# A change to a kernel

A Trainium2 kernel in Tile for eight cores. Each change is traced through the code before it is run; then its result is given, and at the end why.

## The inputs

From the reference program:

~~~python
kernel_name = 'mk_hybrid_d1_jaxref_r8_1bcb6a'
~~~

The reference program's inputs, by name, type and shape, before any split over the cores:

~~~text
L0_attn_a_hidden_states: bfloat16 [4, 512, 256]
L0_attn_a_Wq: bfloat16 [256, 256]
L0_attn_a_bq: bfloat16 [256]
L0_attn_a_Wk: bfloat16 [256, 256]
L0_attn_a_bk: bfloat16 [256]
L0_attn_a_Wv: bfloat16 [256, 256]
L0_attn_a_bv: bfloat16 [256]
L0_attn_a_Wo: bfloat16 [256, 256]
L0_attn_a_bo: bfloat16 [256]
L0_attn_a_latent_keys: bfloat16 [64, 256]
L0_attn_b_Wq: bfloat16 [256, 256]
L0_attn_b_Wk: bfloat16 [256, 256]
L0_attn_b_Wv: bfloat16 [256, 256]
L0_attn_b_Wo: bfloat16 [256, 256]
L0_attn_b_Wg1: bfloat16 [8, 256]
L0_attn_b_Wg2: bfloat16 [256, 8]
L0_attn_b_o_norm_weight: bfloat16 [8]
L0_ffn_Wsh_up: bfloat16 [2, 256, 128]
L0_ffn_Wsh_down: bfloat16 [2, 128, 256]
L0_ffn_Wrt_up: bfloat16 [16, 256, 128]
L0_ffn_Wrt_down: bfloat16 [16, 128, 256]
L0_ffn_W_router: bfloat16 [256, 16]
~~~

## The kernel

This version passes the check below.

~~~python
import math
import numpy as np
import ml_dtypes
import concourse.bass as bass
from concourse import mybir
from concourse.replica_groups import get_cc_xor_peer_info
F32 = mybir.dt.float32
BF16 = mybir.dt.bfloat16
F16 = mybir.dt.float16
ALU = mybir.AluOpType
ACTF = mybir.ActivationFunctionType
AX = mybir.AxisListType
BIG = 1e30
MASK16 = 60000.0
SAFE = 28.0
N_EXP = 16
N_PE = 3
PTW = 768
OFF_A, OFF_B = 64, 576
Q_LO = (0, 64, 128, 192)
def input_shard_spec():
    return {"L0_attn_a_hidden_states": (("core_a", "core_b"), None, None)}
def _parity_tables():
    inv = 1.0 / 10000.0 ** (np.arange(0, 8, 2, dtype=np.float32) / np.float32(8))
    fut = np.zeros((2, 128, 2, 128), np.float32)
    rot = np.zeros((2, 128, 6, 16), np.float32)
    r = np.arange(128)
    def cs(chunk):
        pos = (chunk * 32 + r % 32).astype(np.float32)
        f = pos[:, None] * inv[None, :].astype(np.float32)
        c, s = np.cos(f), np.sin(f)
        return np.concatenate([c, c, -s, s], 1)
    for p in range(2):
        for t in range(2):
            chunk = 2 * (4 * t + r // 32) + p
            rot[p, :, t] = cs(chunk) * np.float32(1.0 / math.sqrt(8))
            for n in range(16):
                b, w = n // 4, n % 4
                kc = 2 * (2 * b + w % 2) + (p if w < 2 else 1 - p)
                fut[p, n, t] = np.where(kc == chunk, BIG, np.where(kc > chunk, -BIG, 0.0))
        for b in range(4):
            w = r // 32
            rot[p, :, 2 + b] = cs(2 * (2 * b + w % 2) + np.where(w < 2, p, 1 - p))
    return fut.reshape(2, 128, 256).astype(ml_dtypes.bfloat16), rot.reshape(2, 128, 96).astype(np.float16)
def _const_tables():
    r = np.arange(128)
    ident = np.eye(128, dtype=np.float32)
    tri = np.where(np.arange(64)[None, :] >= (r % 64)[:, None], 3.0e38, 0.0)
    ind = (r[:, None] // 32 == np.arange(4)[None, :]) / 32.0
    m8 = (r[:, None] // 16 == np.arange(8)[None, :]) * 1.0
    m16 = (r[:, None] // 8 == np.arange(16)[None, :]) * 1.0
    kc = np.zeros((128, 4, 24), np.float32)
    for b in range(4):
        kc[r, b, 4 * b + r // 32] = -MASK16
        kc[:, b, 16] = 256.0
    e0 = np.zeros((128, 128), np.float32)
    e0[0] = 1.0
    rsc = np.where((r % 32 >= 8) & (r % 32 < 24), MASK16, 1.0).astype(np.float32)[:, None]
    t16 = np.concatenate([ident, ind, kc.reshape(128, 96), e0], 1).astype(np.float16)
    pick = (r[:, None] == (np.arange(256) % 16)[None, :]) * 1.0
    tb = np.concatenate([ident, tri, m8, m16, pick], 1).astype(ml_dtypes.bfloat16)
    causal = np.zeros((128, 2, 512), np.float32)
    for t in range(2):
        for q in range(128):
            i = 4 * t + q // 32
            c0 = 128 * (i // 2) + 32 * (i % 2)
            causal[q, t, c0 + q % 32 + 1:c0 + 32] = -BIG
    return t16, tb, rsc, causal.astype(ml_dtypes.bfloat16)
def kernel(tc, ins, outs):
    from contextlib import ExitStack
    nc = tc.nc
    with ExitStack() as es:
        _body(tc, nc, ins, outs[0], es)
def _body(tc, nc, ins, out, es):
    V, S, G, T = nc.vector, nc.scalar, nc.gpsimd, nc.tensor
    W = {k.replace("L0_", ""): v for k, v in ins.items()}
    cpool = es.enter_context(tc.sbuf_pool(name="const", bufs=1))
    wpool = es.enter_context(tc.sbuf_pool(name="work", bufs=2))
    spool = es.enter_context(tc.sbuf_pool(name="small", bufs=4))
    mpool = es.enter_context(tc.sbuf_pool(name="mid", bufs=4))
    psum = es.enter_context(tc.psum_pool(name="psum", bufs=6))
    pacc = es.enter_context(tc.psum_pool(name="pacc", bufs=1))
    ET = mybir.EngineType
    def ct(shape, dt=BF16, name=None):
        return cpool.tile(shape, dt, name=name)
    def ps(shape, dt=F32, name="ps"):
        return psum.tile(shape, dt, tag="ps", name=name)
    prep_n = [0]
    def ps2(shape, dt=F32, name="psp"):
        prep_n[0] ^= 1
        return pacc.tile(shape, dt, tag=f"acc{prep_n[0]}", name=name)
    xown = ct([128, 2, 256], F16, name="xown")
    xpar = ct([128, 2, 256], F16, name="xpar")
    xkv = ct([128, 2, 4, 2, 64], F16, name="xkv")
    gath = [nc.dram_tensor(f"gathered{t}", [4, 256, 256], BF16) for t in range(2)]
    gview = [g.rearrange("b (i q s) d -> b q i s d", i=4, q=2, s=32) for g in gath]
    rank = nc.sync.snap(nc.sync.partition_id())
    par = nc.sync.snap(rank % 2)
    xin = ct([128, 2, 256], name="xin")
    xsrc = W["attn_a_hidden_states"][0].rearrange("(t i q s) d -> q t i s d", t=2, i=4, q=2, s=32)
    for t in range(2):
        nc.sync.dma_start(
            out=xin[:, t, :],
            in_=xsrc[bass.ds(par, 1), t].rearrange("q i s d -> (q i) s d"),
        )
    t16_np, tb_np, rsc_np, causal_np = _const_tables()
    fut_np, rot_np = _parity_tables()
    tb_d = nc.inline_tensor(tb_np, name="const_bf16")
    t16_d = nc.inline_tensor(t16_np, name="const_f16")
    rsc_d = nc.inline_tensor(rsc_np, name="const_f32")
    fut_d = nc.inline_tensor(fut_np, name="future_tables")
    rot_d = nc.inline_tensor(rot_np, name="rope_tables")
    tb = ct([128, tb_np.shape[1]], name="tb")
    t16 = ct([128, t16_np.shape[1]], F16, name="t16")
    rsc = ct([128, 1], F32, name="rsc")
    fut = ct([128, 2, 128], name="fut")
    rot = ct([128, 96], F16, name="rot")
    lat = ct([64, 256], name="lat")
    ident, tri, m8, m16, pick = tb[:, 0:128], tb[:, 128:192], tb[:, 192:200], tb[:, 200:216], tb[:, 216:472]
    ident16, ind = t16[:, 0:128], t16[:, 128:132]
    kconst = t16[:, 132:228].rearrange("p (b c) -> p b c", b=4)
    e0 = t16[:, 228:356]
    def load2(name, eng):
        t = ct([128, 2, 256], name="w_" + name)
        eng.dma_start(out=t[:], in_=W[name].rearrange("(t p) f -> p t f", p=128))
        return t
    nc.scalar.dma_start(out=tb[:], in_=tb_d[:])
    nc.scalar.dma_start(out=lat[:], in_=W["attn_a_latent_keys"][:, :])
    wq_a = load2("attn_a_Wq", nc.scalar)
    wo_a = load2("attn_a_Wo", nc.scalar)
    nc.sync.dma_start(out=t16[:], in_=t16_d[:])
    bqv = ct([128, 2, 2], name="bqv")
    nc.sync.dma_start(out=bqv[:, 0, :], in_=W["attn_a_bq"].rearrange("(t p) -> p t", p=128))
    wv_a = load2("attn_a_Wv", nc.sync)
    nc.sync.dma_start(out=bqv[:, 1, :], in_=W["attn_a_bv"].rearrange("(t p) -> p t", p=128))
    bo = ct([1, 256], name="bo")
    nc.sync.dma_start(out=bo[:], in_=W["attn_a_bo"].rearrange("(o f) -> o f", o=1))
    wr = ct([128, 2, 16], name="wr")
    nc.sync.dma_start(out=wr[:], in_=W["ffn_W_router"].rearrange("(p k) e -> p k e", k=2))
    wup = ct([128, 18, 2, 128], name="wup")
    wdn = ct([128, 18, 256], name="wdn")
    nc.sync.dma_start(out=wup[:, 0:2], in_=W["ffn_Wsh_up"].rearrange("e (p k) d -> p e k d", k=2))
    nc.sync.dma_start(out=wdn[:, 0:2], in_=W["ffn_Wsh_down"].rearrange("e p h -> p e h"))
    wq_b = load2("attn_b_Wq", nc.sync)
    wk_b = load2("attn_b_Wk", nc.sync)
    wv_b = load2("attn_b_Wv", nc.sync)
    wo_b = load2("attn_b_Wo", nc.sync)
    wg1 = ct([8, 256], name="wg1")
    nc.sync.dma_start(out=wg1[:], in_=W["attn_b_Wg1"][:, :])
    wg2 = ct([128, 2, 8], name="wg2")
    nc.sync.dma_start(out=wg2[:], in_=W["attn_b_Wg2"].rearrange("(t p) r -> p t r", p=128))
    for q in range(2):
        sl = slice(8 * q, 8 * q + 8)
        nc.sync.dma_start(out=wup[:, 2 + 8 * q:10 + 8 * q], in_=W["ffn_Wrt_up"][sl].rearrange("e (p k) d -> p e k d", k=2))
        nc.sync.dma_start(out=wdn[:, 2 + 8 * q:10 + 8 * q], in_=W["ffn_Wrt_down"][sl].rearrange("e p h -> p e h"))
    nc.sync.dma_start(out=rsc[:], in_=rsc_d[:])
    nc.sync.dma_start(out=fut[:], in_=fut_d[bass.ds(par, 1)].rearrange("q p (t c) -> (q p) t c", t=2))
    nc.sync.dma_start(out=rot[:], in_=rot_d[bass.ds(par, 1)].rearrange("q p f -> (q p) f"))
    causal_d = nc.inline_tensor(causal_np, name="causal_table")
    causal = ct([128, 2, 512], name="causal")
    nc.sync.dma_start(out=causal[:], in_=causal_d[:])
    onorm = ct([128, 8], name="onorm")
    nc.sync.dma_start(out=onorm[:], in_=W["attn_b_o_norm_weight"][:].partition_broadcast(128))
    cc = es.enter_context(tc.collective(replica_groups=[list(range(8))], shared_outs=[xpar[:], gath[0][:], gath[1][:]], sems=3))
    es.enter_context(tc.manual_schedule(engines={ET.PE, ET.Activation, ET.DVE, ET.Pool}))
    mhalf = ct([128, 16], F32, name="mhalf")
    V.memset(mhalf[:], -0.5)
    rows = ct([128, 256], F16, name="rows")
    V.memset(rows[:], 0.0)
    gpad = ct([128, 2, 128], F16, name="gpad")
    V.memset(gpad[:], 0.0)
    Vt = ct([128, 4, 32, 9], name="Vt")
    V.memset(Vt[:, :, :, 8:9], 1.0)
    dummy = ct([128, 1], F32, name="dummy")
    def kslice(ap, k):
        return ap.rearrange("p (c k) -> p k c", k=2)[:, k]
    def tcols(t):
        return slice(t * 128, (t + 1) * 128)
    class LN:
        def __init__(self, src, t):
            self.src, self.t = src[:, t], t
        def bn(self):
            st = spool.tile([128, 6], F32, name="st")
            self.mv = spool.tile([128, 2], F32, name="mv")
            V.bn_stats(out=st[:], in_=self.src)
            self.st = st
        def fin(self):
            V.bn_aggr(out=self.mv[:], in_=self.st[:])
            self.rs = spool.tile([128, 1], F32, name="rs")
            V.tensor_scalar(out=self.rs[:], in0=self.mv[:, 1:2], scalar1=1e-5, scalar2=None, op0=ALU.add)
            G.tensor_tensor(out=self.rs[:], in0=self.rs[:], in1=mhalf[:, 0:1], op=ALU.pow)
        def stats(self):
            self.bn()
            self.fin()
        def norm(self):
            self.xn = wpool.tile([128, 256], F16, name="xn")
            V.tensor_scalar(
                out=self.xn[:], in0=self.src, scalar1=self.mv[:, 0:1], scalar2=self.rs[:], op0=ALU.subtract, op1=ALU.mult
            )
        def transpose(self):
            self.px = ps([128, 2, 128], F16)
            for k in range(2):
                T.transpose(self.px[:, k], kslice(self.xn[:], k), ident16)
        def put(self, dst):
            self.transpose()
            V.tensor_copy(out=dst, in_=self.px[:])
        def rest(self, dst):
            self.norm()
            self.put(dst)
    S.activation(dummy[:], mhalf[:, 0:1], ACTF.Exp)
    pt = ps([128, 2, 64], BF16)
    for j in range(2):
        T.transpose(pt[:, j], lat[:, j * 128:(j + 1) * 128], ident[0:64, 0:64])
    latT = ct([128, 2, 64], name="latT")
    V.tensor_copy(out=latT[:], in_=pt[:])
    latbd = ct([128, 2, 8, 64], name="latbd")
    for j in range(2):
        (V, G)[j].tensor_tensor(
            out=latbd[:, j],
            in0=latT[:, j].unsqueeze(1).to_broadcast([128, 8, 64]),
            in1=m8.unsqueeze(2).to_broadcast([128, 8, 64]),
            op=ALU.mult,
        )
    x1 = ct([128, 2, 256], F32, name="x1")
    xnT = ct([128, 2, 256], F16, name="xnT1")
    ln = [LN(xin, t) for t in range(2)]
    ln[0].stats()
    amat = ct([128, 2, 1024], F16, name="amat")
    for j in range(2):
        for k in range(2):
            pa = ps([128, 512])
            T.matmul(pa[:], lhsT=kslice(wq_a[:, j], k), rhs=latbd[:, j], start=True, stop=True)
            S.activation(amat[:, k, j * 512:(j + 1) * 512], pa[:], ACTF.Copy, scale=0.25)
    def transpose_w(w, strided):
        pw = ps2([128, 2, 256], BF16)
        for a in range(2):
            for o in range(2):
                src = kslice(w[:, o], a) if strided else w[:, o, a * 128:(a + 1) * 128]
                T.transpose(pw[:, a, o * 128:(o + 1) * 128], src, ident)
        return pw
    pwo = transpose_w(wo_a, False)
    woTa = ct([128, 2, 256], name="woTa")
    S.copy(out=woTa[:], in_=pwo[:])
    bqb = ct([128, 2, 128], name="bqb")
    V.tensor_scalar(
        out=bqb[:], in0=bqv[:, 0, :].unsqueeze(2).to_broadcast([128, 2, 128]), scalar1=0.25, scalar2=None, op0=ALU.mult
    )
    ln[0].rest(xnT[:, :, tcols(0)])
    ln[1].stats()
    ln[1].norm()
    w01 = [ct([128, 16, 64], F16, name=f"w01_{t}") for t in range(2)]
    exs = [ct([128, 16, 64], F16, name=f"ex_{t}") for t in range(2)]
    units = [(t, hh) for t in range(2) for hh in range(2)]
    pls, v8s, d4s, rcs = {}, {}, {}, {}
    def logits(t, hh):
        pl = pls[t, hh] = ps([128, 8, 64])
        for k in range(2):
            T.matmul(pl[:], lhsT=xnT[:, k, tcols(t)], rhs=amat[:, k, hh * 512:(hh + 1) * 512], start=(k == 0), stop=False)
        T.matmul(pl[:], lhsT=bqb[:, hh], rhs=latbd[:, hh], start=False, stop=True)
    def maxes(t, hh):
        pl = pls[t, hh]
        v8 = v8s[t, hh] = ct([128, 8, 8], F32, name=f"v8_{t}{hh}")
        for h in range(8):
            V.max(out=v8[:, h], in_=pl[:, h])
        nm = d4s[t, hh, 0] = ct([128, 8], F32, name=f"nm_{t}{hh}")
        V.tensor_scalar(out=nm[:], in0=v8[:, :, 0], scalar1=-1.0, scalar2=None, op0=ALU.mult)
        d4 = d4s[t, hh] = ct([128, 8, 4], F32, name=f"d4_{t}{hh}")
        V.tensor_tensor(out=d4[:], in0=v8[:, :, 0:4], in1=v8[:, :, 0:1].to_broadcast([128, 8, 4]), op=ALU.subtract)
    def exps(t, hh):
        d4, nm = d4s[t, hh], d4s[t, hh, 0]
        S.activation(d4[:], d4[:], ACTF.Exp)
        for h in range(8):
            S.activation(exs[t][:, hh * 8 + h], pls[t, hh][:, h], ACTF.Exp, bias=nm[:, h:h + 1])
    def mask(t, hh):
        hsl = slice(hh * 8, hh * 8 + 8)
        V.tensor_tensor(
            out=w01[t][:, hsl], in0=pls[t, hh][:], in1=v8s[t, hh][:, :, 3:4].to_broadcast([128, 8, 64]), op=ALU.is_ge
        )
        s4 = spool.tile([128, 8], F32, name="s4")
        rc = spool.tile([128, 8], F16, name="rc")
        V.tensor_reduce(out=s4[:], in_=d4s[t, hh][:], axis=AX.X, op=ALU.add)
        with nc.allow_low_precision("softmax weights are kept in fp16"):
            V.reciprocal(out=rc[:], in_=s4[:])
        G.tensor_tensor(
            out=w01[t][:, hsl], in0=w01[t][:, hsl], in1=rc[:].unsqueeze(2).to_broadcast([128, 8, 64]), op=ALU.mult
        )
    def weigh(t, hh):
        hsl = slice(hh * 8, hh * 8 + 8)
        V.tensor_tensor(out=exs[t][:, hsl], in0=exs[t][:, hsl], in1=w01[t][:, hsl], op=ALU.mult)
    wTs = [ct([128, 8, 128], F16, name=f"wT{t}") for t in range(2)]
    def wtrans(t, q):
        pq = ps([128, 4, 128], F16)
        for u in range(4):
            T.transpose(pq[:, u], exs[t][:, (4 * q + u) * 2:(4 * q + u) * 2 + 2, :], ident16)
        return pq
    def wcopy(t, q, pq):
        (S.copy if q == 0 else V.tensor_copy)(out=wTs[t][:, 4 * q:4 * q + 4], in_=pq[:])
    bmat = ct([128, 8, 256], F16, name="bmat")
    cmat = ct([128, 2, 256], F16, name="cmat")
    pos = {}
    def attn_out(t, q):
        if q == 0:
            pos[t] = ps([128, 256])
            for k in range(2):
                T.matmul(pos[t][:], lhsT=xnT[:, k, tcols(t)], rhs=cmat[:, k], start=(k == 0), stop=False)
            T.matmul(pos[t][:], lhsT=e0, rhs=rows[:], start=False, stop=False)
        for kt in range(4 * q, 4 * q + 4):
            T.matmul(pos[t][:], lhsT=wTs[t][:, kt], rhs=bmat[:, kt], start=False, stop=(kt == 7))
        if q:
            V.tensor_tensor(out=x1[:, t], in0=pos[t][:], in1=xin[:, t], op=ALU.add)
    def bpart(kk):
        pb = ps2([128, 2, 256])
        for u in range(2):
            kt = 2 * kk + u
            T.matmul(
                pb[:, u], lhsT=latbd[:, kt // 4, (kt % 4) * 2:(kt % 4) * 2 + 2, :], rhs=woTa[:, kt // 4],
                start=True, stop=True,
            )
        S.copy(out=bmat[:, 2 * kk:2 * kk + 2], in_=pb[:])
    wqg = ct([128, 2, 512], name="wqg")
    wkv = ct([128, 2, 512], name="wkv")
    woTb = ct([128, 2, 256], name="woTb")
    wg2T = ct([8, 256], name="wg2T")
    def prep(w, strided, dst):
        pw = transpose_w(w, strided)
        S.copy(out=dst, in_=pw[:])
    def gate_weights():
        pg = ps2([8, 256], BF16)
        for o in range(2):
            T.transpose(pg[:, o * 128:(o + 1) * 128], wg2[:, o], ident)
        S.copy(out=wg2T[:], in_=pg[:])
        pg2 = ps2([128, 2, 256])
        for k in range(2):
            T.matmul(pg2[:, k], lhsT=kslice(wg1[:], k), rhs=wg2T[:], start=True, stop=True)
        S.copy(out=wqg[:, :, 256:512], in_=pg2[:])
    Qt = ct([128, 2, 32, 32], F16, name="Qt")
    Kt = ct([128, 4, 32, 32], F16, name="Kt")
    PT = ct([128, 32, PTW], name="PT")
    sel = ct([128, 2 * N_PE, 128], F16, name="sel")
    def warm(n):
        if n:
            pw = ps([128, 512], name="warm")
            for _ in range(n):
                T.matmul(pw[:, 0:256], lhsT=ident, rhs=wup[:, 2], start=True, stop=True)
    logits(0, 0)
    ln[1].transpose()
    bpart(0)
    bpart(1)
    logits(0, 1)
    maxes(0, 0)
    exps(0, 0)
    V.tensor_copy(out=xnT[:, :, tcols(1)], in_=ln[1].px[:])
    bpart(2)
    bpart(3)
    logits(1, 0)
    maxes(0, 1)
    exps(0, 1)
    logits(1, 1)
    pcm = ps2([128, 2, 256])
    for k in range(2):
        for j in range(2):
            T.matmul(pcm[:, k], lhsT=kslice(wv_a[:, j], k), rhs=woTa[:, j], start=(j == 0), stop=(j == 1))
    S.copy(out=cmat[:], in_=pcm[:])
    pbr = ps2([1, 256])
    for j in range(2):
        T.matmul(pbr[:], lhsT=bqv[:, 1, j:j + 1], rhs=woTa[:, j], start=(j == 0), stop=(j == 1))
    mask(0, 0)
    maxes(1, 0)
    exps(1, 0)
    mask(0, 1)
    weigh(0, 0)
    pq = wtrans(0, 0)
    wcopy(0, 0, pq)
    maxes(1, 1)
    exps(1, 1)
    S.activation(dummy[:], exs[1][:, 15, 0:1], ACTF.Gelu)
    V.tensor_tensor(out=rows[0:1], in0=pbr[:], in1=bo[:], op=ALU.add)
    weigh(0, 1)
    pq = wtrans(0, 1)
    mask(1, 0)
    wcopy(0, 1, pq)
    attn_out(0, 0)
    mask(1, 1)
    weigh(1, 0)
    attn_out(0, 1)
    pq = wtrans(1, 0)
    wcopy(1, 0, pq)
    prep(wq_b, True, wqg[:, :, 0:256])
    ln = [LN(x1, t) for t in range(2)]
    weigh(1, 1)
    pq = wtrans(1, 1)
    wcopy(1, 1, pq)
    ln[0].stats()
    prep(wk_b, True, wkv[:, :, 0:256])
    attn_out(1, 0)
    attn_out(1, 1)
    G.tensor_copy(out=sel[:], in_=ident16[:, 0:2 * N_PE].unsqueeze(2).to_broadcast([128, 2 * N_PE, 128]))
    fill = [
        lambda: prep(wv_b, True, wkv[:, :, 256:512]),
        lambda: prep(wo_b, False, woTb[:]),
        gate_weights,
    ]
    flag = ct([1, 1], mybir.dt.int32, name="flag")
    bound = {}
    def gram():
        pgr = bound["p"] = ps2([128, 4, 128])
        for i in range(4):
            w = (wqg, wkv)[i // 2][:, :, 128 * (i % 2):128 * (i % 2) + 128]
            for k in range(2):
                T.matmul(pgr[:, i], lhsT=w[:, k], rhs=w[:, k], start=(k == 0), stop=(k == 1))
    fill.append(gram)
    def row_sums():
        mag = wpool.tile([128, 4, 128], BF16, name="mag")
        S.activation(mag[:], bound["p"][:], ACTF.Abs)
        prs = ps2([128, 4, 16])
        for i in range(4):
            T.matmul(prs[:, i], lhsT=mag[:, i], rhs=m16, start=True, stop=True)
        mx = bound["m"] = spool.tile([128, 2], BF16, name="rowmax")
        V.tensor_reduce(out=mx[:], in_=prs[:].rearrange("p (w f) h -> p w (f h)", w=2), axis=AX.X, op=ALU.max)
    fill.append(row_sums)
    def decide():
        pt_ = ps([1, 2, 128], BF16, name="pbound")
        for i in range(2):
            T.transpose(pt_[:, i], bound["m"][:, i:i + 1], ident)
        top = spool.tile([1, 2], F32, name="top")
        V.tensor_reduce(out=top[:], in_=pt_[:], axis=AX.X, op=ALU.max)
        V.tensor_tensor(out=top[:, 0:1], in0=top[:, 0:1], in1=top[:, 1:2], op=ALU.mult)
        V.tensor_scalar(out=flag[:], in0=top[:, 0:1], scalar1=(SAFE * math.sqrt(8) / 256) ** 2, scalar2=None, op0=ALU.is_gt)
    def ffn(src, ln, fill, emit, clears=None, nw=(0, 0, 0, 0), late=None):
        xT = wpool.tile([128, 2, 256], F16, name="xT")
        gT = wpool.tile([128, 256], F16, name="gT")
        pr = ps([128, 2, 16], name="pr")
        r8 = spool.tile([128, 2, 8], F32, name="r8")
        th = spool.tile([128, 2, 16], F32, name="th")
        ln[1].bn()
        ln[0].norm()
        ln[1].fin()
        warm(nw[0])
        ln[0].put(xT[:, :, tcols(0)])
        warm(nw[3])
        for k in range(2):
            T.matmul(pr[:, 0], lhsT=xT[:, k, tcols(0)], rhs=wr[:, k], start=(k == 0), stop=(k == 1))
        warm(nw[1])
        ln[1].rest(xT[:, :, tcols(1)])
        warm(nw[2])
        for k in range(2):
            T.matmul(pr[:, 1], lhsT=xT[:, k, tcols(1)], rhs=wr[:, k], start=(k == 0), stop=(k == 1))
        if clears:
            clears()
        for f in fill[:2]:
            f()
        mids = [None] * 9
        def up(i):
            pu = ps([128, 2, 256])
            for u in range(2):
                for k in range(2):
                    T.matmul(pu[:, u], lhsT=wup[:, 2 * i + u, k], rhs=xT[:, k], start=(k == 0), stop=(k == 1))
            mids[i] = cpool.tile([128, 2, 256], BF16, tag=f"mid_{i}", name=f"mid_{i}")
            S.activation(mids[i][:], pu[:], ACTF.Gelu)
        gates = {}
        def gate_pe(i):
            gates[i] = ps([128, 2, 256])
            for u in range(2):
                T.matmul(gates[i][:, u], lhsT=sel[:, 2 * i + u - 2], rhs=gT[:], start=True, stop=True)
        def gate_dve(i):
            gates[i] = mpool.tile([128, 2, 256], F16, name="gb")
            for u in range(2):
                V.stream_shuffle(out=gates[i][:, u].bitcast(F32), in_=gT[:].bitcast(F32), mask=[2 * i + u - 2] * 32)
        def weight(i, eng):
            eng.tensor_tensor(out=mids[i][:], in0=mids[i][:], in1=gates[i][:], op=ALU.mult)
        def down(i, t):
            for u in range(2):
                e = 2 * i + u
                T.matmul(acc[t][:], lhsT=mids[i][:, u, tcols(t)], rhs=wdn[:, e], start=(e == 0), stop=(e == 17))
        for t in range(2):
            V.max(out=r8[:, t], in_=pr[:, t])
        V.tensor_tensor(out=th[:], in0=pr[:], in1=r8[:, :, 0:1].to_broadcast([128, 2, 16]), op=ALU.subtract)
        S.activation(th[:], th[:], ACTF.Tanh, scale=0.5)
        top2 = spool.tile([128, 2, 16], F32, name="top2")
        re = spool.tile([128, 2, 16], F32, name="re")
        rsum = spool.tile([128, 2], F32, name="rsum")
        V.tensor_tensor(out=top2[:], in0=pr[:], in1=r8[:, :, 1:2].to_broadcast([128, 2, 16]), op=ALU.is_ge)
        V.tensor_scalar(out=re[:], in0=th[:], scalar1=-1.0, scalar2=1.0, op0=ALU.mult, op1=ALU.add)
        V.reciprocal(out=re[:], in_=re[:])
        V.scalar_tensor_tensor(out=re[:], in0=th[:], scalar=1.0, in1=re[:], op0=ALU.add, op1=ALU.mult)
        V.tensor_reduce(out=rsum[:], in_=re[:], axis=AX.X, op=ALU.add)
        V.tensor_tensor(out=top2[:], in0=top2[:], in1=re[:], op=ALU.mult)
        V.reciprocal(out=rsum[:], in_=rsum[:])
        V.tensor_tensor(
            out=gpad[:].rearrange("p t (q c) -> p t q c", q=4)[:, :, :, 0:16],
            in0=top2[:].unsqueeze(2).to_broadcast([128, 2, 4, 16]),
            in1=rsum[:].unsqueeze(2).unsqueeze(3).to_broadcast([128, 2, 4, 16]), op=ALU.mult,
        )
        for f in fill[2:]:
            f()
        acc = [pacc.tile([128, 256], F32, tag=f"acc{t}", name=f"acc{t}") for t in range(2)]
        early = 1 if fill else 4
        for i in range(early):
            up(i)
        pg = ps([128, 256], F16)
        for t in range(2):
            T.transpose(pg[:, tcols(t)], gpad[:, t], ident16)
        V.tensor_copy(out=gT[:], in_=pg[:])
        gate_dve(4)
        for i in range(early, 5):
            up(i)
        for i in range(1, 4):
            gate_pe(i)
            weight(i, V)
            gate_dve(i + 4)
            if i < 3:
                weight(i + 3, G)
            up(i + 4)
        up(8)
        weight(6, V)
        gate_dve(8)
        weight(7, V)
        weight(8, V)
        order = [(i, t) for i in range(4) for t in range(2)]
        order += [(4, 0), (5, 0), (6, 0), (4, 1), (7, 0), (8, 0)]
        order += [(i, 1) for i in range(5, 9)]
        for n, (i, t) in enumerate(order):
            down(i, t)
            if n == 7 and late:
                late()
            if (i, t) == (8, 0):
                emit(0, acc[0])
        emit(1, acc[1])
    x2 = ct([128, 2, 256], F32, name="x2")
    ln3 = []
    def emit1(t, a):
        V.tensor_tensor(out=x2[:, t], in0=a[:], in1=x1[:, t], op=ALU.add)
        ln3.append(LN(x2, t))
        ln3[t].bn()
        if t:
            ln3[0].norm()
        ln3[t].fin()
    def clears():
        G.memset(PT[:, :, 0:64], 0.0)
        G.memset(PT[:, :, 512:576], 0.0)
        G.memset(Qt[:], 0.0)
        for b in range(4):
            G.tensor_copy(out=Kt[:, b, :, 8:32], in_=kconst[:, b].unsqueeze(1).to_broadcast([128, 32, 24]))
    ffn(x1, ln, fill, emit1, clears, nw=(2, 0, 2, 2), late=decide)
    for t in range(2):
        if t:
            ln3[t].norm()
        ln3[t].transpose()
        px = ln3[t].px
        V.tensor_copy(out=xown[:, :, tcols(t)], in_=px[:])
        S.copy(out=xkv[:, :, 2 * t:2 * t + 2, 0], in_=px[:].rearrange("p k (b s) -> p k b s", b=2))
    inc0 = 16
    for arm in tc.SwitchCoreId([mybir.EngineType.Pool], n=256):
        peer = get_cc_xor_peer_info(arm.logical, 1, node_id_4=arm.node_id_4)
        inc0 = bin(peer.peer_dma_mask).count("1")
        cc.remote_dma(
            xpar[:].rearrange("p k t -> p (k t)"), xown[:].rearrange("p k t -> p (k t)"),
            remote_sem=cc.sems[0], pid=peer.peer_pid, routing_id=peer.peer_routing_id, dma_engine_mask=peer.peer_dma_mask,
        )
    cc.wait_inc(cc.sems[0], inc0, acquire=[xpar[:]])
    qc = ct([128, 2, 256], F16, name="qc")
    kc = ct([128, 4, 256], F16, name="kc")
    sig = ct([128, 2, 256], F32, name="sig")
    def rope(pq, i, dst, cmp):
        raw = wpool.tile([128, 2, 32, 8], F16, name="raw")
        S.copy(out=raw[:].rearrange("p i h d -> p (i h d)"), in_=pq.rearrange("p i c -> p (i c)"))
        a = wpool.tile([128, 2, 32, 8], F16, name="ra")
        b = wpool.tile([128, 2, 32, 8], F16, name="rb")
        cs = rot[:, 16 * i:16 * i + 32].rearrange("p (i c) -> p i c", i=2)
        def tab(lo, hi):
            return cs[:, :, lo:hi].unsqueeze(2).to_broadcast([128, 2, 32, hi - lo])
        cv = cmp.rearrange("p i (h d) -> p i h d", d=8)
        V.tensor_tensor(out=a[:], in0=raw[:], in1=tab(0, 8), op=ALU.mult)
        V.tensor_tensor(out=b[:, :, :, 0:4], in0=raw[:, :, :, 4:8], in1=tab(8, 12), op=ALU.mult)
        V.tensor_tensor(out=b[:, :, :, 4:8], in0=raw[:, :, :, 0:4], in1=tab(12, 16), op=ALU.mult)
        V.tensor_tensor(out=cv, in0=a[:], in1=b[:], op=ALU.add)
        G.tensor_copy(out=dst, in_=cv)
    def project(src, w):
        pp = ps([128, 2, 256], name="pp")
        for i in range(2):
            for k in range(2):
                T.matmul(pp[:, i], lhsT=src(k, i), rhs=w(k), start=(k == 0), stop=(k == 1))
        return pp
    qTc = ct([128, 2, 256], F16, name="qTc")
    pq = project(lambda k, i: xown[:, k, tcols(i)], lambda k: wqg[:, k, 0:256])
    rope(pq[:], 0, Qt[:, :, :, 0:8], qc[:])
    pgg = project(lambda k, i: xown[:, k, tcols(i)], lambda k: wqg[:, k, 256:512])
    S.activation(sig[:], pgg[:], ACTF.Tanh, scale=0.5)
    S.activation(dummy[:], sig[:, 1, 0:1], ACTF.Exp)
    unsafe = nc.values_load(flag[0:1, 0:1], engines=(ET.PE, ET.DVE), min_val=0, max_val=1)
    V.tensor_copy(out=xkv[:, :, :, 1], in_=xpar[:].rearrange("p k (b s) -> p k b s", b=4))
    raws = []
    for b in (0, 2):
        pk = project(lambda k, i: xkv[:, k, b + i], lambda k: wkv[:, k, 0:256])
        raw = wpool.tile([128, 2, 32, 8], F16, name="rawk")
        S.copy(out=raw[:].rearrange("p i h d -> p (i h d)"), in_=pk[:].rearrange("p i c -> p (i c)"))
        raws.append(raw)
    pqc = ps([128, 2, 256], F16)
    for t in range(2):
        for f in range(2):
            T.transpose(pqc[:, f, tcols(t)], qc[:, t, 128 * f:128 * f + 128], ident16)
    S.copy(out=qTc[:], in_=pqc[:])
    def vproj(b):
        pv_ = project(lambda k, i: xkv[:, k, b + i], lambda k: wkv[:, k, 256:512])
        S.copy(out=Vt[:, b:b + 2, :, 0:8], in_=pv_[:].rearrange("p i (h d) -> p i h d", d=8))
    vproj(0)
    pkm = pacc.tile([128, 2, 16], F32, tag="acc0", name="pkm")
    kbd = ct([128, 2, 16, 16], F16, name="kbd")
    pgts = [None, None]
    def rope_k(j, f):
        hs = slice(16 * f, 16 * f + 16)
        raw = raws[j]
        a = wpool.tile([128, 2, 16, 8], F16, name="ka")
        b = wpool.tile([128, 2, 16, 8], F16, name="kb")
        cs = rot[:, 32 + 32 * j:64 + 32 * j].rearrange("p (i c) -> p i c", i=2)
        def tab(lo, hi):
            return cs[:, :, lo:hi].unsqueeze(2).to_broadcast([128, 2, 16, hi - lo])
        V.tensor_tensor(out=a[:], in0=raw[:, :, hs], in1=tab(0, 8), op=ALU.mult)
        V.tensor_tensor(out=b[:, :, :, 0:4], in0=raw[:, :, hs, 4:8], in1=tab(8, 12), op=ALU.mult)
        V.tensor_tensor(out=b[:, :, :, 4:8], in0=raw[:, :, hs, 0:4], in1=tab(12, 16), op=ALU.mult)
        cv = kc[:, 2 * j:2 * j + 2, 128 * f:128 * f + 128].rearrange("p i (h d) -> p i h d", d=8)
        V.tensor_tensor(out=cv, in0=a[:], in1=b[:], op=ALU.add)
        G.tensor_copy(out=Kt[:, 2 * j:2 * j + 2, hs, 0:8], in_=cv)
    def kmean(f):
        for b in range(4):
            T.matmul(pkm[:, f, 4 * b:4 * b + 4], lhsT=kc[:, b, 128 * f:128 * f + 128], rhs=ind, start=True, stop=True)
    def block_diag(f):
        V.tensor_tensor(
            out=kbd[:, f], in0=pkm[:, f].unsqueeze(1).to_broadcast([128, 16, 16]),
            in1=m16.unsqueeze(2).to_broadcast([128, 16, 16]), op=ALU.mult,
        )
    def gate_future(f):
        if f:
            pgts[f] = pacc.tile([128, 2, 16, 16], F32, tag="acc1", name="pgt1")
        else:
            pgts[f] = ps([128, 2, 16, 16], name="pgt")
        for t in range(2):
            T.matmul(pgts[f][:, t], lhsT=fut[:, t], rhs=pick, start=(t == 0), stop=False)
    def gate_scores(f):
        for t in range(2):
            T.matmul(pgts[f][:, t], lhsT=qTc[:, f, tcols(t)], rhs=kbd[:, f], start=False, stop=(t == 1))
    KT = ct([128, 8, 512], F16, name="KT")
    QT = ct([128, 8, 256], F16, name="QT")
    g8 = ct([128, 2, 32, 8], F32, name="g8")
    thr = ct([128, 2, 32], F32, name="thr")
    gts = ct([128, 2, 16, 16], F32, name="gts")
    def gating(gp):
        hs = slice(8 * gp, 8 * gp + 8)
        src = pgts[0] if gp < 2 else gts
        h0 = 16 * (gp // 2)
        for t in range(2):
            for h in range(8 * gp, 8 * gp + 8):
                V.max(out=g8[:, t, h], in_=src[:, t, h - h0])
        V.tensor_scalar(out=thr[:, :, hs], in0=g8[:, :, hs, 3], scalar1=-1e29, scalar2=None, op0=ALU.max)
        V.tensor_tensor(
            out=Qt[:, :, hs, 8:24], in0=src[:, :, 8 * gp - h0:8 * gp - h0 + 8],
            in1=thr[:, :, hs].unsqueeze(3).to_broadcast([128, 2, 8, 16]), op=ALU.is_lt,
        )
    def ktrans(gp, eng=None):
        pk = ps([128, 2, 512], F16, name="pk")
        for v in range(2):
            g = 2 * gp + v
            for b in range(4):
                T.transpose(pk[:, v, b * 128:(b + 1) * 128], Kt[:, b, 4 * g:4 * g + 4, :], ident16)
        (eng or (S.copy if gp < 2 else V.tensor_copy))(out=KT[:, 2 * gp:2 * gp + 2], in_=pk[:])
    def qtrans(gp):
        pq = ps([128, 2, 256], F16, name="pq")
        for v in range(2):
            g = 2 * gp + v
            for t in range(2):
                T.transpose(pq[:, v, tcols(t)], Qt[:, t, 4 * g:4 * g + 4, :], ident16)
        V.tensor_scalar(out=QT[:, 2 * gp:2 * gp + 2], in0=pq[:], scalar1=rsc[:], scalar2=None, op0=ALU.mult)
    po = [pacc.tile([128, 32, 9], F32, tag=f"acc{t}", name=f"po{t}") for t in range(2)]
    def scores(p):
        g, j = 2 * (p // 2), 2 * (p % 2)
        rr = [slice(32 * (j + u), 32 * (j + u) + 32) for u in range(2)]
        sa = {(v, u): ps([128, 448], name="sa") for v in range(2) for u in range(2)}
        sb = [ps([128, 2, 192], name="sb") for u in range(2)]
        def mm(dst, v, u, k0, q0):
            T.matmul(dst, lhsT=KT[rr[u], g + v, k0:k0 + 128], rhs=QT[rr[u], g + v, q0:256], start=True, stop=True)
        for v in range(2):
            for u in range(2):
                mm(sa[v, u][:, 192:448], v, u, 0, 0)
            for u in range(2):
                mm(sa[v, u][:, 0:192], v, u, 128, 64)
            for u in range(2):
                S.activation(PT[:, 4 * (g + v) + j + u, 64:512], sa[v, u][:], ACTF.Exp)
        for v in range(2):
            for u in range(2):
                mm(sb[u][:, v, 64:192], v, u, 256, 128)
            for u in range(2):
                mm(sb[u][:, v, 0:64], v, u, 384, 192)
        for u in range(2):
            h0 = 4 * g + j + u
            hs = slice(h0, h0 + 5, 4)
            S.activation(PT[:, hs, 576:768], sb[u][:], ACTF.Exp)
    def mins(p):
        g, j = 2 * (p // 2), 2 * (p % 2)
        for u in range(2):
            h0 = 4 * g + j + u
            hs = slice(h0, h0 + 5, 4)
            w1 = PT[0:64, hs, 64:448].rearrange("p h (a c) -> p h a c", a=2)[:, :, :, 0:64]
            w2 = PT[0:64, hs, 576:704].rearrange("p h (a c) -> p h a c", a=2)
            for w in (w1, w2):
                V.tensor_tensor(
                    out=w, in0=w, in1=tri[0:64].unsqueeze(1).unsqueeze(1).to_broadcast([64, 2, 2, 64]), op=ALU.min
                )
    def pv(p):
        g, j = 2 * (p // 2), 2 * (p % 2)
        for h in (4 * g + j, 4 * g + j + 4, 4 * g + j + 1, 4 * g + j + 5):
            for t, o, b, st, sp in (
                (0, 0, 1, True, False), (0, 256, 0, False, True),
                (1, 128, 1, True, False), (1, 384, 0, False, False), (1, 512, 3, False, False), (1, 640, 2, False, True),
            ):
                T.matmul(po[t][:, h], lhsT=PT[:, h, o:o + 128], rhs=Vt[:, b, h], start=st, stop=sp)
    fin = ct([128, 2, 256], F16, name="fin")
    finT = ct([128, 2, 256], F16, name="finT")
    def epilogue(f, tail):
        hf = slice(16 * f, 16 * f + 16)
        fs = slice(128 * f, 128 * f + 128)
        mss, sqs = [], []
        for t in range(2):
            sq = wpool.tile([128, 16, 9], F32, name="sq")
            S.activation(sq[:], po[t][:, hf], ACTF.Square)
            sqs.append(sq)
        for t in range(2):
            sq = sqs[t]
            ms = spool.tile([128, 16], F32, name="ms")
            V.tensor_reduce(out=ms[:], in_=sq[:, :, 0:8], axis=AX.X, op=ALU.add)
            V.scalar_tensor_tensor(out=ms[:], in0=sq[:, :, 8], scalar=8e-6, in1=ms[:], op0=ALU.mult, op1=ALU.add)
            if tail:
                S.activation(ms[:], ms[:], ACTF.Sqrt, scale=0.5)
            else:
                V.tensor_scalar(out=ms[:], in0=ms[:], scalar1=0.5, scalar2=None, op0=ALU.mult)
                G.tensor_tensor(out=ms[:], in0=ms[:], in1=mhalf[:], op=ALU.pow)
            mss.append(ms)
        yield
        for t in range(2):
            ms = mss[t]
            if tail:
                V.reciprocal(out=ms[:], in_=ms[:])
            on = wpool.tile([128, 16, 8], F32, name="on")
            V.tensor_tensor(out=on[:], in0=po[t][:, hf, 0:8], in1=ms[:].unsqueeze(2).to_broadcast([128, 16, 8]), op=ALU.mult)
            V.tensor_tensor(out=fin[:, t, fs], in0=on[:].rearrange("p h d -> p (h d)"), in1=sig[:, t, fs], op=ALU.mult)
        yield
        for t in range(2):
            pf = ps([128, 128], F16)
            T.transpose(pf[:], fin[:, t, fs], ident16)
            (S.copy if tail and t == 0 else V.tensor_copy)(out=finT[:, f, tcols(t)], in_=pf[:])
    gate_future(0)
    rope_k(0, 0)
    rope_k(1, 0)
    kmean(0)
    block_diag(0)
    gate_scores(0)
    vproj(2)
    rope_k(0, 1)
    ktrans(0)
    gating(0)
    rope_k(1, 1)
    ktrans(1)
    qtrans(0)
    gate_future(1)
    kmean(1)
    block_diag(1)
    V.scalar_tensor_tensor(
        out=sig[:].rearrange("p t (h d) -> p (t h) d", d=8), in0=sig[:].rearrange("p t (h d) -> p (t h) d", d=8),
        scalar=1.0, in1=onorm[:].unsqueeze(1).to_broadcast([128, 64, 8]), op0=ALU.add, op1=ALU.mult,
    )
    with tc.If(unsafe > 0):
        pg1 = ps([128, 2, 16, 16], name="pg1")
        for t in range(2):
            T.matmul(pg1[:, t], lhsT=fut[:, t], rhs=pick, start=True, stop=False)
            T.matmul(pg1[:, t], lhsT=qTc[:, 1, tcols(t)], rhs=kbd[:, 1], start=False, stop=True)
        V.tensor_copy(out=gts[:], in_=pg1[:])
        for gp in range(1, 4):
            gating(gp)
            qtrans(gp)
        for gp in range(2, 4):
            ktrans(gp, V.tensor_copy)
        rmax = ct([128, 2, 32], F32, name="rmax")
        for h in range(32):
            r = slice(32 * (h % 4), 32 * (h % 4) + 32)
            for t in range(2):
                pm = ps([128, 512], name="pm")
                T.matmul(pm[:], lhsT=ident, rhs=causal[:, t], start=True, stop=False)
                T.matmul(pm[:], lhsT=QT[r, h // 4, tcols(t)], rhs=KT[r, h // 4, :], start=False, stop=True)
                V.tensor_reduce(out=rmax[:, t, h:h + 1], in_=pm[:], axis=AX.X, op=ALU.max)
        V.tensor_scalar(out=Qt[:, :, :, 24], in0=rmax[:], scalar1=-1.0 / 256, scalar2=None, op0=ALU.mult)
        qtrans(0)
    ep = epilogue(0, False)
    for p in range(8):
        if p >= 2:
            pv(p - 2)
        if p == 5:
            next(ep)
        scores(p)
        if p == 0:
            gating(1)
        if p == 1:
            gate_scores(1)
            V.tensor_copy(out=gts[:], in_=pgts[1][:])
        if p in (2, 4):
            gating(p // 2 + 1)
        if p % 2 == 1 and p < 6:
            qtrans(p // 2 + 1)
        mins(p)
        if p in (2, 4):
            ktrans(1 + p // 2)
    S.activation(dummy[:], PT[:, 31, 767:768], ACTF.Sqrt)
    pv(6)
    next(ep)
    pv(7)
    for _ in ep:
        pass
    ep = epilogue(1, True)
    next(ep)
    S.activation(dummy[:], mhalf[:, 0:1], ACTF.Gelu)
    for _ in ep:
        pass
    x3 = ct([128, 2, 256], F32, name="x3")
    ln5 = []
    for t in range(2):
        pw = ps([128, 256])
        for f in range(2):
            T.matmul(pw[:], lhsT=finT[:, f, tcols(t)], rhs=woTb[:, f], start=(f == 0), stop=(f == 1))
        V.tensor_tensor(out=x3[:, t], in0=pw[:], in1=x2[:, t], op=ALU.add)
        ln5.append(LN(x3, t))
        if t == 0:
            ln5[t].stats()
    x4 = ct([128, 2, 256], name="x4")
    def emit2(t, a):
        V.tensor_tensor(out=x4[:, t], in0=a[:], in1=x3[:, t], op=ALU.add)
        for arm in tc.SwitchCoreId([mybir.EngineType.Pool], n=256):
            me = arm.logical % 8
            if me:
                peer = get_cc_xor_peer_info(arm.logical, me, node_id_4=arm.node_id_4)
                cc.remote_dma(
                    gview[t][me // 2, me % 2], x4[:, t],
                    remote_sem=cc.sems[1 + t], pid=peer.peer_pid, routing_id=peer.peer_routing_id,
                    dma_engine_mask=peer.peer_dma_mask,
                )
            else:
                n = 0
                for r in range(1, 8):
                    p = get_cc_xor_peer_info(arm.logical + r, r, node_id_4=arm.node_id_4)
                    n += bin(p.peer_dma_mask).count("1")
                cc.wait_inc(cc.sems[1 + t], n, acquire=[gath[t][:]])
    ffn(x3, ln5, [], emit2, nw=(10, 3, 2, 2))
    ov = out.rearrange("b (t i q s) d -> b q t i s d", t=2, i=4, q=2, s=32)
    with tc.If(rank < 1):
        for t in range(2):
            nc.sync.dma_start(out=ov[0, 0, t], in_=x4[:, t])
        for t in range(2):
            nc.sync.dma_start(out=out[1:4, 256 * t:256 * t + 256], in_=gath[t][1:4])
            nc.sync.dma_start(out=ov[0, 1, t], in_=gview[t][0, 1])
~~~

## The check

Each version is built for the chip and then run in the instruction-level simulator with its race detector on. The run must end, and the outputs must be finite and agree with the reference within bounds. A version can fail by a data race, a semaphore race, a deadlock, NaN or inf, wrong values, a read of memory that it has not written, or a refusal by the build. The simulator fills memory that was never written with NaN and refuses most reads of bytes that still belong to an earlier tile. Tile gives a tile its slot at its first write; tiles of one tag take their slots in the order in which the code first writes them, while other ready work may be reordered; a deadlock over slots is found when the kernel is built.

## Change 1, to the kernel above

~~~diff
--- before.py
+++ after.py
@@ -14,7 +14,6 @@
 MASK16 = 60000.0
 SAFE = 28.0
 N_EXP = 16
-N_PE = 3
 PTW = 768
 OFF_A, OFF_B = 64, 576
 Q_LO = (0, 64, 128, 192)
@@ -172,6 +171,15 @@
     Vt = ct([128, 4, 32, 9], name="Vt")
     V.memset(Vt[:, :, :, 8:9], 1.0)
     dummy = ct([128, 1], F32, name="dummy")
+    Qt = ct([128, 2, 32, 32], F16, name="Qt")
+    Kt = ct([128, 4, 32, 32], F16, name="Kt")
+    PT = ct([128, 32, PTW], name="PT")
+    G.memset(PT[:, :, 0:64], 0.0)
+    G.memset(PT[:, :, 512:576], 0.0)
+    G.memset(Qt[:], 0.0)
+    def key_consts(bs):
+        for b in bs:
+            G.tensor_copy(out=Kt[:, b, :, 8:32], in_=kconst[:, b].unsqueeze(1).to_broadcast([128, 32, 24]))
     def kslice(ap, k):
         return ap.rearrange("p (c k) -> p k c", k=2)[:, k]
     def tcols(t):
@@ -333,10 +341,6 @@
         for k in range(2):
             T.matmul(pg2[:, k], lhsT=kslice(wg1[:], k), rhs=wg2T[:], start=True, stop=True)
         S.copy(out=wqg[:, :, 256:512], in_=pg2[:])
-    Qt = ct([128, 2, 32, 32], F16, name="Qt")
-    Kt = ct([128, 4, 32, 32], F16, name="Kt")
-    PT = ct([128, 32, PTW], name="PT")
-    sel = ct([128, 2 * N_PE, 128], F16, name="sel")
     def warm(n):
         if n:
             pw = ps([128, 512], name="warm")
@@ -368,6 +372,7 @@
     maxes(1, 0)
     exps(1, 0)
     mask(0, 1)
+    key_consts((0, 1))
     weigh(0, 0)
     pq = wtrans(0, 0)
     wcopy(0, 0, pq)
@@ -381,6 +386,7 @@
     wcopy(0, 1, pq)
     attn_out(0, 0)
     mask(1, 1)
+    key_consts((2, 3))
     weigh(1, 0)
     attn_out(0, 1)
     pq = wtrans(1, 0)
@@ -394,31 +400,25 @@
     prep(wk_b, True, wkv[:, :, 0:256])
     attn_out(1, 0)
     attn_out(1, 1)
-    G.tensor_copy(out=sel[:], in_=ident16[:, 0:2 * N_PE].unsqueeze(2).to_broadcast([128, 2 * N_PE, 128]))
-    fill = [
-        lambda: prep(wv_b, True, wkv[:, :, 256:512]),
-        lambda: prep(wo_b, False, woTb[:]),
-        gate_weights,
-    ]
     flag = ct([1, 1], mybir.dt.int32, name="flag")
     bound = {}
     def gram():
-        pgr = bound["p"] = ps2([128, 4, 128])
+        pgr = bound["p"] = ps([128, 4, 128])
         for i in range(4):
             w = (wqg, wkv)[i // 2][:, :, 128 * (i % 2):128 * (i % 2) + 128]
             for k in range(2):
                 T.matmul(pgr[:, i], lhsT=w[:, k], rhs=w[:, k], start=(k == 0), stop=(k == 1))
-    fill.append(gram)
     def row_sums():
         mag = wpool.tile([128, 4, 128], BF16, name="mag")
         S.activation(mag[:], bound["p"][:], ACTF.Abs)
-        prs = ps2([128, 4, 16])
+        prs = ps([128, 4, 16])
         for i in range(4):
             T.matmul(prs[:, i], lhsT=mag[:, i], rhs=m16, start=True, stop=True)
+        bound["s"] = prs
+    def decide():
+        prs = bound["s"]
         mx = bound["m"] = spool.tile([128, 2], BF16, name="rowmax")
         V.tensor_reduce(out=mx[:], in_=prs[:].rearrange("p (w f) h -> p w (f h)", w=2), axis=AX.X, op=ALU.max)
-    fill.append(row_sums)
-    def decide():
         pt_ = ps([1, 2, 128], BF16, name="pbound")
         for i in range(2):
             T.transpose(pt_[:, i], bound["m"][:, i:i + 1], ident)
@@ -426,7 +426,7 @@
         V.tensor_reduce(out=top[:], in_=pt_[:], axis=AX.X, op=ALU.max)
         V.tensor_tensor(out=top[:, 0:1], in0=top[:, 0:1], in1=top[:, 1:2], op=ALU.mult)
         V.tensor_scalar(out=flag[:], in0=top[:, 0:1], scalar1=(SAFE * math.sqrt(8) / 256) ** 2, scalar2=None, op0=ALU.is_gt)
-    def ffn(src, ln, fill, emit, clears=None, nw=(0, 0, 0, 0), late=None):
+    def ffn(src, ln, emit, nw):
         xT = wpool.tile([128, 2, 256], F16, name="xT")
         gT = wpool.tile([128, 256], F16, name="gT")
         pr = ps([128, 2, 16], name="pr")
@@ -445,10 +445,6 @@
         warm(nw[2])
         for k in range(2):
             T.matmul(pr[:, 1], lhsT=xT[:, k, tcols(1)], rhs=wr[:, k], start=(k == 0), stop=(k == 1))
-        if clears:
-            clears()
-        for f in fill[:2]:
-            f()
         mids = [None] * 9
         def up(i):
             pu = ps([128, 2, 256])
@@ -458,11 +454,7 @@
             mids[i] = cpool.tile([128, 2, 256], BF16, tag=f"mid_{i}", name=f"mid_{i}")
             S.activation(mids[i][:], pu[:], ACTF.Gelu)
         gates = {}
-        def gate_pe(i):
-            gates[i] = ps([128, 2, 256])
-            for u in range(2):
-                T.matmul(gates[i][:, u], lhsT=sel[:, 2 * i + u - 2], rhs=gT[:], start=True, stop=True)
-        def gate_dve(i):
+        def spread(i):
             gates[i] = mpool.tile([128, 2, 256], F16, name="gb")
             for u in range(2):
                 V.stream_shuffle(out=gates[i][:, u].bitcast(F32), in_=gT[:].bitcast(F32), mask=[2 * i + u - 2] * 32)
@@ -491,38 +483,25 @@
             in0=top2[:].unsqueeze(2).to_broadcast([128, 2, 4, 16]),
             in1=rsum[:].unsqueeze(2).unsqueeze(3).to_broadcast([128, 2, 4, 16]), op=ALU.mult,
         )
-        for f in fill[2:]:
-            f()
         acc = [pacc.tile([128, 256], F32, tag=f"acc{t}", name=f"acc{t}") for t in range(2)]
-        early = 1 if fill else 4
-        for i in range(early):
+        for i in range(5):
             up(i)
         pg = ps([128, 256], F16)
         for t in range(2):
             T.transpose(pg[:, tcols(t)], gpad[:, t], ident16)
         V.tensor_copy(out=gT[:], in_=pg[:])
-        gate_dve(4)
-        for i in range(early, 5):
+        for i in range(5, 9):
             up(i)
-        for i in range(1, 4):
-            gate_pe(i)
+        for i in (1, 3, 5, 7):
+            spread(i)
+            spread(i + 1)
             weight(i, V)
-            gate_dve(i + 4)
-            if i < 3:
-                weight(i + 3, G)
-            up(i + 4)
-        up(8)
-        weight(6, V)
-        gate_dve(8)
-        weight(7, V)
-        weight(8, V)
+            weight(i + 1, G if i < 5 else V)
         order = [(i, t) for i in range(4) for t in range(2)]
         order += [(4, 0), (5, 0), (6, 0), (4, 1), (7, 0), (8, 0)]
         order += [(i, 1) for i in range(5, 9)]
-        for n, (i, t) in enumerate(order):
+        for i, t in order:
             down(i, t)
-            if n == 7 and late:
-                late()
             if (i, t) == (8, 0):
                 emit(0, acc[0])
         emit(1, acc[1])
@@ -535,13 +514,12 @@
         if t:
             ln3[0].norm()
         ln3[t].fin()
-    def clears():
-        G.memset(PT[:, :, 0:64], 0.0)
-        G.memset(PT[:, :, 512:576], 0.0)
-        G.memset(Qt[:], 0.0)
-        for b in range(4):
-            G.tensor_copy(out=Kt[:, b, :, 8:32], in_=kconst[:, b].unsqueeze(1).to_broadcast([128, 32, 24]))
-    ffn(x1, ln, fill, emit1, clears, nw=(2, 0, 2, 2), late=decide)
+    ffn(x1, ln, emit1, nw=(2, 4, 3, 2))
+    prep(wv_b, True, wkv[:, :, 256:512])
+    gram()
+    gate_weights()
+    prep(wo_b, False, woTb[:])
+    row_sums()
     for t in range(2):
         if t:
             ln3[t].norm()
@@ -549,6 +527,7 @@
         px = ln3[t].px
         V.tensor_copy(out=xown[:, :, tcols(t)], in_=px[:])
         S.copy(out=xkv[:, :, 2 * t:2 * t + 2, 0], in_=px[:].rearrange("p k (b s) -> p k b s", b=2))
+    decide()
     inc0 = 16
     for arm in tc.SwitchCoreId([mybir.EngineType.Pool], n=256):
         peer = get_cc_xor_peer_info(arm.logical, 1, node_id_4=arm.node_id_4)
@@ -846,7 +825,7 @@
                     p = get_cc_xor_peer_info(arm.logical + r, r, node_id_4=arm.node_id_4)
                     n += bin(p.peer_dma_mask).count("1")
                 cc.wait_inc(cc.sems[1 + t], n, acquire=[gath[t][:]])
-    ffn(x3, ln5, [], emit2, nw=(10, 3, 2, 2))
+    ffn(x3, ln5, emit2, nw=(10, 3, 2, 2))
     ov = out.rearrange("b (t i q s) d -> b q t i s d", t=2, i=4, q=2, s=32)
     with tc.If(rank < 1):
         for t in range(2):
~~~

### Trace

1. The diff in order.
- `N_PE` is deleted.
- `Qt`, `Kt`, `PT` are created early. Three Pool memsets run there, and `key_consts` is defined.
- `sel` (128 × 6 × 128 fp16, 1536 B per partition) is removed.
- `key_consts((0, 1))` follows `mask(0, 1)`, and `key_consts((2, 3))` follows `mask(1, 1)`.
- The `fill` list goes. `gram` and `row_sums` draw from tag `ps` (6 banks) instead of `acc0/acc1`. The row maximum moves into `decide`.
- `ffn` loses `fill`, `clears` and `late`. `gate_pe` is gone, and `spread` covers i = 1..8. All nine `up` calls precede the weighting.
- `prep(wv_b)`, `gram`, `gate_weights`, `prep(wo_b)` and `row_sums` follow the first `ffn`. `decide` follows the `xown` loop.
- The first call's warm counts become (2, 4, 3, 2).

2. Are any names left dangling? `sel` and `N_PE` were used in `gate_pe`, the `sel` tile and its Pool copy, all removed. `fill`, `late`, `early` and `clears` have no remaining use. Both calls pass `emit` third and `nw` by keyword, matching `def ffn(src, ln, emit, nw)`. `PTW` stays. SBUF use shrinks by 1536 B.

3. Early buffers. Who writes `PT[:, :, 0:64]`, `PT[:, :, 512:576]` and `Qt` before their first reads? The same Pool memsets, now earlier. The Exp activations write 64:512 and 576:768, so together all 768 columns are covered. `rope` writes `Qt[..., 0:8]` and `gating` writes 8:24 long afterwards, so no early write is overwritten by a later memset. Column 24 is written only in the `unsafe` branch, and 25:32 remain zero.

4. `key_consts` reads `kconst`, a slice of `t16`, filled by `nc.sync.dma_start(out=t16[:], in_=t16_d[:])` before any of this. Pool reads SBUF only. The calls (0,1) and (2,3) fill all four blocks of `Kt[..., 8:32]`, and `rope_k` fills 0:8. `ktrans` is the first reader and comes later. On Pool the neighbours are the `w01` multiplies and the `pow` of `ln[0].stats()`, on different bytes. The copies wait only on a load, so no circular wait arises.

5. Do the gates for experts 0 to 5 mean the same thing by shuffle? Formerly `sel[:, j]` picked row j of `gT`. `gpad` is written at `(q c)` with q = 4 and c in 0:16, so after the transpose row 32q + e holds expert e in every quadrant. `mask=[2 * i + u - 2] * 32` gives index 0 for i=1,u=0; 7 for i=4,u=1; 15 for i=8,u=1. Each is below 16, so a valid row is broadcast inside each quadrant. Columns 256 fp16 become 128 fp32, the width of `gates[i][:, u].bitcast(F32)`.

6. Could the fp32 view damage fp16 pairs? A zero high half with a nonzero low half is an fp32 subnormal pattern. The passing kernel already moves experts 6 to 15 this way with equally sparse gates, and the data class for 0 to 5 is no different. Weights are finite and at most about 1, so no NaN pattern appears.

7. `gb` slots, 4 in `mpool`. First trip: spread 1, 2 take slots 0, 1; V weights 1, Pool weights 2. Second trip: 3, 4 take slots 2, 3. Third: 5 can reuse slot 0 after V's weight(1), and 6 can reuse slot 1 after Pool's weight(2). Pool's weight(2) needs `mids[2]` (Gelu) and `gates[2]`, both produced earlier. Last trip: if 8 takes the slot of 4, it waits on Pool's weight(4), which needs spread(4), earlier on V. No cycle. Each index 1..8 is weighted exactly once, and `mids[0]` (shared experts) stays unweighted as before.

8. PSUM `ps` slots in `ffn`. Live: `pr`, then five `pu`, six in all; `pg` is the seventh and must wait for one to free. The `pu` banks free by Gelu on Activation, queued after the Tanh. Tanh waits on V's subtraction, which waits on the router matmuls, all earlier on PE. `pr` is freed by V's `is_ge`, which does not need `pg`. `pg` itself needs `gpad`, from that same V chain. up(5..8) then wait only for Gelus and V's copy of `pg`. The build finds no loop here.

9. Warm tiles. `warm(4)` and `warm(3)` write `pw[:, 0:256]` from `wup[:, 2]` and are never read; their banks free when PE finishes. The second `ffn` already uses nonzero values in all four places.

10. `acc` tags. The first `ffn`'s `acc0/acc1` follow `prep(wq_b)` and `prep(wk_b)`, whose banks are freed by `S.copy`. After the call, `prep(wv_b)` takes an acc bank freed by `emit1`'s V add. `gate_weights` takes two and `prep(wo_b)` one, alternating, each emptied by `S.copy`. `prep_n` parity shifts because gram and row_sums no longer toggle it, but either tag merely waits on an earlier reader. `pkm` takes `acc0` afterwards.

11. Are gram's operands ready? It reads `wqg[:, :, 0:256]` and `wkv[:, :, 0:256]`, written by the preps of `wq_b` and `wk_b` before `ffn`. `gate_weights` writes only 256:512. The four groups in one bank run consecutively, each complete before the next start flag; the Trainium skill's PSUM page says that flag clears bits, not data, so finished sums survive.

12. `prs` is held from `row_sums` to `decide`. Between lie two `px` banks; with `pgr` and `pt_` that is five at most. PE's `pt_` transposes wait for V's `mx`, which waits for matmuls issued earlier. V's `top` then waits on those transposes. `bound["s"]` and `bound["m"]` are set before use. `flag` is written before `values_load(flag...)`, which follows the first projections.

13. Later weights: `wkv[..., 256:512]` is read by `vproj`, `wqg[..., 256:512]` by the gate projection, and `woTb` near the end. All come after the moved preps. The remote copy of `xown` still follows both V copies; `decide` adds only PE and V work.

14. Weighing: the riskiest new access is expert gating through `spread` for i = 1..3 with its four slots. It closes with the row layout of `gpad` and the `weight` lines that free each slot in order. No race, unwritten read or slot cycle shows in the printed lines, so the forecast is a pass.

Verdict before the run: it passes the check (chance of passing: 91 in 100).

### Result

The version passed the check.

## Why change 1 passed

A near version deadlocked:

~~~text
concourse.bass_interp.DeadlockException: Deadlock detected!
Tile psp_726 (needed by I-727, InstMatmult from kernel.py::342) is waiting for a slot of tag 'acc1' of pool 'pacc' (bufs=1); all of that tag's slots are held by psp_713.
If the tiles on a line above must be live at the same time, raise bufs= for their tag or give some of them another tag.
Core 0, ins I-728, InstMatmult from kernel.py::342 deadlocked waiting for instruction I-727, InstMatmult from kernel.py::342 to start in instruction I-728
Core 0, ins I-729, InstTensorCopy from kernel.py::343 deadlocked waiting for instruction I-728, InstMatmult from kernel.py::342 to complete in instruction I-729
[cut]
~~~

From that version to this one:

~~~diff
--- before.py
+++ after.py
@@ -404,5 +404,5 @@
     bound = {}
     def gram():
-        pgr = bound["p"] = ps2([128, 4, 128])
+        pgr = bound["p"] = ps([128, 4, 128])
         for i in range(4):
             w = (wqg, wkv)[i // 2][:, :, 128 * (i % 2):128 * (i % 2) + 128]
@@ -412,5 +412,5 @@
         mag = wpool.tile([128, 4, 128], BF16, name="mag")
         S.activation(mag[:], bound["p"][:], ACTF.Abs)
-        prs = ps2([128, 4, 16])
+        prs = ps([128, 4, 16])
         for i in range(4):
             T.matmul(prs[:, i], lhsT=mag[:, i], rhs=m16, start=True, stop=True)
@@ -519,6 +519,6 @@
     gram()
     gate_weights()
+    prep(wo_b, False, woTb[:])
     row_sums()
-    prep(wo_b, False, woTb[:])
     for t in range(2):
         if t:
~~~

The change puts `gate_weights()` between `gram()` and `row_sums()`. `pgr` is therefore written, then kept until `S.activation(mag[:], bound["p"][:], ACTF.Abs)`, while three more preparation tiles pass, two of `gate_weights` and one of `prep(wo_b)`. The line that keeps this right is `pgr = bound["p"] = ps([128, 4, 128])`, which takes one of six `ps` banks.

The near version drew `pgr` from `ps2`, whose two tags have one slot each. Nine `ps2` calls come before, so `prep(wv_b)` gets `acc0`, `pgr` gets `acc1`, `pg` gets `acc0` and `pg2` needs `acc1` again. The message says that `psp_726`, needed by I-727, waits for `acc1` held by `psp_713`. The I-727 and I-728 matmuls and the I-729 copy match `pg2` and `S.copy(out=wqg[:, :, 256:512], in_=pg2[:])`; the holder is not named further, but the tag count makes it `pgr`.

Only the Abs releases `pgr`, and it stands behind that copy on Activation. The copy waits for the matmuls, which wait for the slot: a cycle.

The rule is the code's `bufs=1`, tag order and the engine order fixed by `tc.manual_schedule`, with the message. Here the four remaining `ps2` tiles after the first `ffn` are each emptied by an `S.copy` before their tag returns. In the starting kernel `gram` ran after `gate_weights`, with `row_sums` next, so no tile of its tag came between.

On a chip. No chip run of this version is shown, and a pass in the simulator leaves that open.

The trace in hindsight. The forecast was right. Step 10 decided it: each of the four preparation tiles after the first `ffn` is emptied by its own `S.copy`. Step 12 counted the `ps` banks. Neither saw that moving `pgr` out of `ps2` is what prevents a cycle.

Step 10 is false in "parity shifts because gram and row_sums no longer toggle it". In the starting kernel both ran after the four other preparation tiles. The tags change because `gate_weights` now precedes `prep(wo_b)`: `pg` moves from `acc0` to `acc1` and `pg2` from `acc1` to `acc0`, while `prep(wo_b)` stays on `acc1`.

Step 14 named the shuffled gates as riskiest; the near run points to the tag of `pgr`. The pass settles, in the build and the simulator, the doubts on the `gb` slots and the fp32 view of the gates.

To carry over. When a PSUM tile is kept across helper calls that draw from alternating one-slot tags, count the tag of each later tile and check that the kept tile's last reader does not sit on its engine's queue behind work that needs the same slot.
